# A change to a kernel

A Trainium2 kernel in raw Bass. Each change is traced through the code before it is run; then its result is given, and at the end why.

## The inputs

From the reference program:

~~~python
kernel_name = 'mk_adj_resnorm_d1_adj_1024_13214b'
_drawn_inputs = setup_inputs
def setup_inputs(seed: int = 0):
    np.random.seed(seed)
    _w = jnp.asarray
    def _rec_inputs():
        import jax
        import jax.numpy as jnp
        _gk = jax.random.key(seed)
        x = -0.000125 + 0.9999 * jax.random.normal(jax.random.fold_in(_gk, 1), (16, 1024, 1024), jnp.float32)
        _a = jax.random.bernoulli(jax.random.fold_in(_gk, 2), 0.03125, (16, 1024, 1024))
        _a = jnp.logical_or(_a, jnp.swapaxes(_a, -1, -2))
        _a = jnp.logical_or(_a, jnp.eye(1024, dtype=bool))
        _af = _a.astype(jnp.float32)
        _af = _af * jax.random.uniform(jax.random.fold_in(_gk, 3), (16, 1024, 1024), jnp.float32, 0.05, 0.999994)
        adj = _af
        return x, adj
    x, adj = _rec_inputs()
    def _L0_gnn_setup():
        import jax, jax.numpy as jnp
        import numpy as np
        B, N, H, E = (64, 512, 1024, 4)
        BN_EPS = 1e-05
        key = jax.random.key(seed)
        ks = jax.random.split(key, 6)
        x = jax.random.normal(ks[0], (B, N, H), dtype=jnp.float32)
        adj = jax.random.uniform(ks[1], (B, N, N), dtype=jnp.float32)
        stdv = 1.0 / np.sqrt(H)
        expert_w = jax.random.uniform(ks[2], (E, H, H), minval=-stdv, maxval=stdv, dtype=jnp.float32)
        r_std = 1.0 / np.sqrt(H)
        router_w = jax.random.uniform(ks[3], (H, E), minval=-r_std, maxval=r_std, dtype=jnp.float32)
        router_b = jax.random.uniform(ks[4], (E,), minval=-r_std, maxval=r_std, dtype=jnp.float32)
        bn_gamma = jnp.ones((E, H), dtype=jnp.float32)
        bn_beta = jnp.zeros((E, H), dtype=jnp.float32)
        return {'x': x, 'adj': adj, 'router_w': router_w, 'router_b': router_b, 'expert_w': expert_w, 'bn_gamma': bn_gamma, 'bn_beta': bn_beta}
    _L0_gnn_all = _L0_gnn_setup()
    _L0_gnn_in = {k: v for k, v in _L0_gnn_all.items() if k in ('router_w', 'router_b', 'expert_w', 'bn_gamma', 'bn_beta', )}
    del _L0_gnn_all
    return {
        "x": x,
        "adj": adj,
        "L0_gnn_router_w": _L0_gnn_in["router_w"],
        "L0_gnn_router_b": _L0_gnn_in["router_b"],
        "L0_gnn_expert_w": _L0_gnn_in["expert_w"],
        "L0_gnn_bn_gamma": _L0_gnn_in["bn_gamma"],
        "L0_gnn_bn_beta": _L0_gnn_in["bn_beta"],
    }
def setup_inputs(seed=0):
    import zlib
    import numpy as np
    out = dict(_drawn_inputs(seed))
    spreads = {'L0_gnn_bn_gamma': (1.0, 0.2), 'L0_gnn_bn_beta': (0.0, 0.1)}
    factors = {}
    for name, (base, spread) in spreads.items():
        noise = np.random.default_rng([zlib.crc32(name.encode()), seed]).standard_normal(out[name].shape)
        drawn = base * np.exp(spread * noise) if base else spread * noise
        out[name] = jnp.asarray(drawn.astype(out[name].dtype))
    for name, factor in factors.items():
        out[name] = (out[name] * factor).astype(out[name].dtype)
    return out
~~~

## The kernel

This version passes the check below. Parts that the changes do not touch are left out, as marked.

~~~python
from contextlib import ExitStack
import concourse.bass as bass
from concourse import mybir
F32 = mybir.dt.float32
F32R = mybir.dt.float32r
BF16 = mybir.dt.bfloat16
U32 = mybir.dt.uint32
ALU = mybir.AluOpType
ACT = mybir.ActivationFunctionType
AX_X = mybir.AxisListType.X
P = 128
BANK = 512
BN_EPS = 1e-5
LN_EPS = 1e-5
STEPS = 7
RUNS = 2
ALL = RUNS * STEPS
def graph_layer(nc, x, adj, router_w, router_b, expert_w, bn_gamma, bn_beta, y):
    B, N, H = x.shape
    E = router_w.shape[1]
    K = expert_w.shape[2]
    C = H // P
    HALF = N // 2
    HC = C // 2
    assert N == H == K and C == 8 and E == 4 and HALF == BANK
    SCORES = 8
    GB = 2 * E * C
    QUADRANT = 32
# ... lines 29 to 34 stand in the diff
    outT_blocks = outT.rearrange("b (i c p) (j n) -> b i j p c n", i=2, p=P, j=2)
    outT_units = outT.rearrange("b (c p) (j n) -> b j p c n", p=P, j=2)
    TILES = HALF // P
    x_units = x.rearrange("b (j t p) h -> (b j) p t h", j=2, p=P)
    y_units = y.rearrange("b (j t p) h -> (b j) p t h", j=2, p=P)
    with ExitStack() as whole:
        def sem(name):
            return whole.enter_context(nc.semaphore(name))
        def sb(name, shape, dt=F32):
            return whole.enter_context(nc.sbuf_tensor(name, shape, dt))
        KB = 1024
        at = -(-nc.sbuf_base // 32) * 32
        sb("region", [P, (200 * KB + at - nc.sbuf_base) // 4])
        ADJ, LSRC, ZT, SR, TR, OUT, RAW = (at + n * 32 * KB for n in range(7))
        def place(name, shape, offset, dt=F32):
            return nc.alloc_sbuf_tensor_at(name, shape, dt, offset=offset)
        adjT = place("adjT", [P, C, N], ADJ)
        L = [place(f"l{n}", [P, HC, HALF], LSRC + n * 8 * KB) for n in range(4)]
        zT = place("zT", [P, C, N], ZT)
        out = place("out", [P, C, N], OUT)
        s_hi = [place(f"s_hi{q}", [P, 2, HALF], SR + q * 8 * KB, F32R) for q in range(4)]
        s_lo = [place(f"s_lo{q}", [P, 2, HALF], SR + q * 8 * KB + 4 * KB, F32R) for q in range(4)]
        s_sum = [place(f"s_sum{q}", [P, 2, HALF], SR + q * 8 * KB + 4 * KB) for q in range(4)]
        t_hi = [place(f"t_hi{q}", [P, 2, HALF], TR + q * 8 * KB, F32R) for q in range(4)]
# ... lines 59 to 65 stand in the diff
        out_u = [place(f"out_u{s}", [P, C, HALF], o) for s, o in enumerate(SLOT_AT)]
        x_u = [place(f"x_u{s}", [P, TILES, H], o + 16 * KB) for s, o in enumerate(SLOT_AT)]
        x_last = [place(f"x_last{j}", [P, TILES, H], ADJ + j * 16 * KB) for j in range(2)]
        ones = sb("ones", [P, P])
        ident = sb("ident", [P, P])
        sums = sb("sums", [P, B, C, 3])
        junk = sb("junk", [P, N], BF16)
# ... lines 73 to 79 stand in the diff
        r_b = sb("r_b", [1, SCORES])
        quadrant_sums = sb("quadrant_sums", [P, H // QUADRANT])
        shares = sb("shares", [P, SCORES])
        scores = sb("scores", [1, SCORES])
# ... lines 84 to 88 left out
        ln_stats = place("ln_stats", [P, TILES, 2, 6], RAW)
        ln_var_eps = place("ln_var_eps", [P, TILES], RAW + 256)
        ln_mv = place("ln_mv", [P, TILES, 2], RAW + 320)
        ln_scale = [place(f"ln_scale{i}", [P, TILES], RAW + 384 + 32 * i) for i in range(SLOTS)]
# ... lines 93 to 100 stand in the diff
            return tile[:, chunks, j * HALF:(j + 1) * HALF]
        def part(tile, u):
            return tile[:, 2 * u:2 * u + 2, :]
# ... lines 104 to 110 stand in the diff
        l_in = [sem(f"l_in{n}") for n in range(4)]
        adj_in = [sem(f"adj_in{n}") for n in range(RAWS)]
        adj_first_in = [sem(f"adj_first_in{n}") for n in range(C - RAWS)]
        adj_turned = sem("adj_turned")
        combined = sem("combined")
# ... lines 116 to 122 stand in the diff
        out_stored = [sem(f"out_stored{n}") for n in range(4)]
        squared = sem("squared")
        bn_steps, bn_var, bn_inverse, bn_ready = (sem(n) for n in ("bn_steps", "bn_var", "bn_inverse", "bn_ready"))
        out_in = [sem(f"out_in{s}") for s in range(SLOTS)]
        x_in = [sem(f"x_in{s}") for s in range(SLOTS)]
        x_last_in = [sem(f"x_last_in{j}") for j in range(2)]
        y_last_stored = [sem(f"y_last_stored{j}") for j in range(2)]
        y_stored = [sem(f"y_stored{s}") for s in range(SLOTS)]
        relu_done, tile_turned, tile_added, ln_taken, ln_aggregated, ln_var, ln_inverse, ln_ready, y_ready = (
            sem(n) for n in ("relu_done", "tile_turned", "tile_added", "ln_taken", "ln_aggregated", "ln_var",
# ... lines 133 to 137 left out
        def combined_after(b, j, n):
            return b * 32 + (j // STEPS * 16 + n)
        ACT_FIRST, DVE_FIRST = 5, 3
        def act_evac_after(b, run, n):
            return b * 10 + (ACT_FIRST + 5 * run + n)
        def dve_evac_after(b, run, n):
            return b * 6 + (DVE_FIRST + 3 * run + n)
        def l_landed(b, run):
# ... lines 146 to 151 stand in the diff
                def load_adj(tile, src, landed):
# ... lines 153 to 172 stand in the diff
                def load_experts(b):
                    sp.wait_ge(chosen, b + 1)
                    sp.sem_inc(carried, 1)
# ... lines 176 to 183 stand in the diff
                    load_x(n, b + 1)
                with sp.Fori(0, B - 1) as b:
# ... lines 186 to 202 stand in the diff
                def load_out(graph, j, s):
                    sp.dma_start(out_u[s][:], outT_units[graph, j]).then_inc(out_in[s], 16)
                def load_rows(unit, s):
                    sp.dma_start(x_u[s][:], x_units[unit]).then_inc(x_in[s], 16)
                for n in range(4):
                    sp.wait_ge(out_stored[n], 16 * B)
                sp.wait_ge(lo_ready, splits_after(last, ALL - 1, 1))
# ... lines 210 to 225 left out
                with sp.Fori(0, UNITS // SLOTS - 1) as i:
                    for s in range(SLOTS):
                        sp.wait_ge(tile_turned, i * (SLOTS * TILES) + (2 + s + 1) * TILES)
                        load_out(i * 3 + (3 + s // 2), s % 2, s)
                        sp.wait_ge(y_stored[s], i * 16 + 16)
                        load_rows(i * SLOTS + (SLOTS + s), s)
            @block.gpsimd
            def _(pool):
                pool.memset(ones[:], 1.0).then_inc(const_ready, 1)
                pool.memset(ident[:], 0.0).then_inc(const_ready, 1)
                pool.wait_ge(const_ready, 2)
# ... lines 237 to 256 stand in the diff
                def inverse(unit, n):
                    pool.wait_ge(ln_var, unit + 1)
                    pool.tensor_tensor(ln_scale[n][:], ln_var_eps[:], minus_half[:, 0, 0:TILES],
                                       ALU.pow).then_inc(ln_inverse, 1)
                for j in range(2):
                    inverse(j, j)
                with pool.Fori(0, UNITS // SLOTS) as i:
                    for s in range(SLOTS):
                        inverse(i * SLOTS + (2 + s), s)
            @block.tensor
            def _(pe):
                pe.wait_ge(const_ready, 3)
                pe.wait_ge(gb_in, 32)
                pe.transpose(p_gb, gb_rows[:], ident[0:GB, 0:GB]).then_inc(gb_turned, 1)
                def pair(bank_set, step, u):
                    q = (2 * step + u) % 4
                    first, close = step % STEPS in (0, 1, 3) and u == 0, u == 1
                    for t in range(2):
                        for i in range(HC):
                            rows = slice(i * P, (i + 1) * P)
                            for n, (st, mv) in enumerate(((s_hi, t_hi), (s_hi, t_lo), (s_lo, t_hi))):
                                last = pe.matmul(acc[bank_set][:, i, :], st[q][:, t, rows], mv[q][:, t, :],
# ... lines 279 to 284 stand in the diff
                        if s == 0:
                            pe.wait_ge(dve_evac, dve_evac_after(b, run, 0))
                        if s == 1:
                            pe.wait_ge(act_evac, act_evac_after(b, run, 0))
                        if s == 3:
                            pe.wait_ge(dve_evac, dve_evac_after(b, run, 1))
                        if s in (2, 4, 5, 6):
                            pe.wait_ge(act_evac, act_evac_after(b, run, {2: 1, 4: 2, 5: 3, 6: 4}[s]))
                        for u in range(2):
# ... lines 294 to 320 stand in the diff
                    pe.wait_ge(relu_done, unit + 1)
                    for t in range(TILES):
                        pe.wait_ge(tile_added, unit * TILES + (t + 1))
                        for c in range(C):
                            last = pe.transpose(tile_ps[t][:, c * P:(c + 1) * P], rows_of(c, t), ident[:])
                        last.then_inc(tile_turned, 1)
                for j in range(2):
                    turn_unit(j, lambda c, t: out[:, c, j * HALF + t * P:j * HALF + (t + 1) * P])
                with pe.Fori(0, UNITS // SLOTS) as i:
                    for s in range(SLOTS):
# ... lines 331 to 343 stand in the diff
                    act.sem_inc(s, 16)
                def prepare(b, j, u):
                    b, j = b + j // ALL, j % ALL
                    run, s = divmod(j, STEPS)
                    q = (2 * j + u) % 4
                    r = zT if run else adjT
                    if s == 0:
                        act.wait_ge(l_in[0], l_landed(b, run))
                    elif s == 1:
                        act.wait_ge(l_in[1], l_landed(b, run))
# ... lines 354 to 385 left out
                def evacuate(b, j):
                    run, s = divmod(j, STEPS)
                    if s not in (0, 2, 3, 4, 6):
                        return
                    dest = out if run else zT
                    i2, j2 = {0: (0, 0), 2: (1, 0), 3: (1, 1), 4: (0, 1), 6: (0, 1)}[s]
                    if run and s != 6:
                        act.wait_ge(out_stored[2 * i2 + j2], b * 16 + 16)
                    if s == 6:
                        act.wait_ge(dve_evac, dve_evac_after(b, run, 2))
                    act.wait_ge(pairs_done, pairs_after(b, j, 1))
                    if run and s == 6:
                        act.sem_inc(carried, 1)
                        for c in range(HC):
                            last = act.activation(out[:, c, HALF:N], acc[(run + s) % 2][:, c, :], ACT.Copy,
                                                  accum_out=sums_of(b, c, 1))
# ... lines 402 to 439 stand in the diff
                        act.sem_inc(carried, 1)
                    for c in range(C):
                        last = act.activation(unit_out(c), unit_out(c), ACT.Relu,
                                              bias=shift[:, graph, c:c + 1], scale=scale[:, graph, c:c + 1])
                    last.then_inc(relu_done, 1)
                def normalise_and_store(unit, rows, n, dest, stored):
                    act.wait_ge(ln_ready, unit + 1)
                    for t in range(TILES):
                        last = act.activation(rows[:, t, :], rows[:, t, :], ACT.Identity,
# ... lines 449 to 476 left out
            def _(dve):
# ... lines 478 to 483 left out
                def turn_next(b, c):
                    turn(c, adj_raw[c % RAWS], (adj_in[c % RAWS], b * 256 + 64 * (c // RAWS + 2)))
                def prepare(b, j, u):
# ... lines 487 to 490 left out
                    r11, r12, r21, r22 = (quarter(r, i, jj, u) for i in range(2) for jj in range(2))
                    l11, l12, l21, l22 = (part(t, u) for t in L)
                    def combine(dest, a, c, op):
                        dve.tensor_tensor(dest, a, c, op).then_inc(combined, 1)
# ... lines 495 to 502 stand in the diff
                        base = 4 + 5 * u
                        if run == 0 and u == 0:
                            dve.wait_ge(adj_turned, b * C + C)
                        if run == 1 and u == 0:
                            dve.wait_ge(act_evac, act_evac_after(b, 0, 5))
                            dve.wait_ge(dve_evac, dve_evac_after(b, 0, 3))
                        combine(r11, r12, r11, ALU.subtract)
                        dve.wait_ge(combined, combined_after(b, j, 4))
# ... lines 511 to 526 left out
                def add_and_sum(b, first, half, other):
                    for c in range(HC):
                        dest = out[:, first + c, half * HALF:(half + 1) * HALF]
                        last = dve.scalar_tensor_tensor(out=dest, in0=dest, scalar=1.0, in1=other(c), op0=ALU.mult,
                                                        op1=ALU.add, accum_out=sums_of(b, first + c, half))
                    last.then_inc(dve_evac, 1)
                def add_product(b, j):
                    run, s = divmod(j, STEPS)
                    dest = quarter(out if run else zT, 0 if s == 1 else 1, 0)
                    dve.wait_ge(act_evac, act_evac_after(b, run, 1 if s == 1 else 2))
                    dve.wait_ge(pairs_done, pairs_after(b, j, 1))
                    if run:
                        add_and_sum(b, 0 if s == 1 else HC, 0, lambda c: acc[(run + s) % 2][:, c, :])
                    else:
                        dve.tensor_tensor(dest, dest, acc[(run + s) % 2][:], ALU.add).then_inc(dve_evac, 1)
                def add_c22(b, run):
                    tile = out if run else zT
                    dve.wait_ge(act_evac, act_evac_after(b, run, 4))
                    if run:
                        add_and_sum(b, HC, 1, lambda c: out[:, c, HALF:N])
                    else:
                        dve.tensor_tensor(quarter(tile, 1, 1), quarter(tile, 1, 1), quarter(tile, 0, 1),
                                          ALU.add).then_inc(dve_evac, 1)
# ... lines 550 to 556 stand in the diff
                    dve.tensor_reduce(quadrant_sums[:].rearrange("p (a k) -> p a k", a=2),
                                      free.rearrange("p a (k i) -> p a k i", i=QUADRANT), AX_X,
                                      ALU.add).then_inc(router_dve, 1)
                    dve.wait_ge(router_dve, b * 5 + 3)
                    dve.tensor_tensor(weighted, r_w[:].rearrange("p k e -> p e k"),
                                      quadrant_sums[:].unsqueeze(1).to_broadcast([P, SCORES, H // QUADRANT]),
# ... lines 563 to 571 stand in the diff
                    dve.max(best[:], scores[:]).then_inc(router_dve, 1)
                    dve.wait_ge(router_dve, b * 5 + 5)
                    dve.sem_inc(carried, 1)
                    dve.max_index(best_at[:], best[:], scores[:]).then_inc(chosen, 1)
# ... lines 576 to 617 stand in the diff
                    dve.wait_ge(bn_steps, done[0])
# ... lines 619 to 624 stand in the diff
                    then(dve.tensor_reduce(per_count[:], is_expert[:], AX_X, ALU.add))
                    then(dve.tensor_scalar(per_count[:], per_count[:], float(N), 1.0, ALU.mult, ALU.max))
                    then(dve.reciprocal(per_count[:], per_count[:]))
                def batch_norm_factors(n):
                    chunks = PARTS[n]
                    dve.wait_ge(squared, (B - 1) * C + (n + 1) * HC + 1)
                    dve.wait_ge(act_evac, act_evac_after(B - 1, 1, 5))
                    products = bn_scratch[:, 0:E * B * HC]
                    by_expert = products.rearrange("p (e b c) -> p e b c", e=E, b=B)
                    of_graph = is_expert[:].unsqueeze(3).to_broadcast([P, E, B, HC])
                    count_of = per_count[:].unsqueeze(2).to_broadcast([P, E, HC])
                    then(dve.tensor_tensor(sums[:, :, chunks, 0], sums[:, :, chunks, 0], sums[:, :, chunks, 1], ALU.add))
                    for m, moment in ((0, mean), (2, var)):
                        total = sums[:, :, chunks, m]
                        then(dve.tensor_tensor(by_expert, total.unsqueeze(1).to_broadcast([P, E, B, HC]),
                                               of_graph, ALU.mult))
                        then(dve.tensor_reduce(moment[:], by_expert.rearrange("p e b c -> p e c b"), AX_X, ALU.add))
                        then(dve.tensor_tensor(moment[:], moment[:], count_of, ALU.mult))
                    then(dve.tensor_tensor(mean_sq[:], mean[:], mean[:], ALU.mult))
                    then(dve.tensor_tensor(var[:], var[:], mean_sq[:], ALU.subtract))
                    dve.tensor_scalar(var[:], var[:], BN_EPS, None, ALU.add).then_inc(bn_var, 1)
                    dve.wait_ge(bn_inverse, n + 1)
                    then(dve.tensor_tensor(var[:], var[:], gamma_beta[:, 0, :, chunks], ALU.mult))
                    then(dve.tensor_tensor(mean[:], mean[:], var[:], ALU.mult))
                    then(dve.tensor_tensor(mean[:], gamma_beta[:, 1, :, chunks], mean[:], ALU.subtract))
                    by_graph = products.rearrange("p (b c e) -> p b c e", e=E, b=B)
                    expert_of = is_expert[:].rearrange("p e b -> p b e").unsqueeze(2).to_broadcast([P, B, HC, E])
                    for table, own in ((var, scale), (mean, shift)):
                        then(dve.tensor_tensor(by_graph, expert_of,
                                               table[:].rearrange("p e c -> p c e").unsqueeze(1).to_broadcast([P, B, HC, E]),
# ... lines 655 to 667 stand in the diff
                    for t in range(TILES):
                        dve.wait_ge(tile_turned, unit * TILES + (t + 1))
                        dve.tensor_tensor(rows[:, t, :], rows[:, t, :], tile_ps[t], ALU.add).then_inc(tile_added, 1)
                        dve.wait_ge(tile_added, unit * TILES + (TILES + t + 1))
                        for half in range(2):
                            last = dve.bn_stats(ln_stats[:, t, half, :], rows[:, t, half * BANK:(half + 1) * BANK])
                        last.then_inc(ln_taken, 1)
                    dve.wait_ge(ln_taken, unit * TILES + TILES)
                    dve.sem_inc(carried, 1)
                    for t in range(TILES):
                        last = dve.bn_aggr(ln_mv[:, t, :], ln_stats[:, t].rearrange("p a s -> p (a s)"))
# ... lines 679 to 703 left out
~~~

## The check

Each version is built for the chip and then run in the instruction-level simulator with its race detector on. The run must end, and the outputs must be finite and agree with the reference within bounds. A version can fail by a data race, a semaphore race, a deadlock, NaN or inf, wrong values, a read of memory that it has not written, or a refusal by the build. The simulator fills memory that was never written with NaN and refuses most reads of bytes that still belong to an earlier tile.

## Change 1, to the kernel above

~~~diff
--- before.py
+++ after.py
@@ -29,6 +29,7 @@
     QUADS = P // QUADRANT
     RAWS = 2
     adj_blocks = adj.rearrange("b (c i r) (j m) -> b c j r i m", i=QUADS, r=QUADRANT, j=QUADS)
+    x_rows = x.rearrange("b (c p) (i h) -> b c p i h", p=P, i=2)
     x_blocks = x.rearrange("b (j c r) (i h) -> b i j r c h", j=QUADS, r=QUADRANT, i=2)
     w_blocks = expert_w.rearrange("e (j t p) (i k) -> e i j p t k", j=2, p=P, i=2)
     outT = nc.dram_tensor("outT_scratch", (B, K, N), F32, kind="Internal").ap()
@@ -59,7 +60,7 @@
         t_lo = [place(f"t_lo{q}", [P, 2, HALF], TR + q * 8 * KB + 4 * KB, F32R) for q in range(4)]
         t_sum = [place(f"t_sum{q}", [P, 2, HALF], TR + q * 8 * KB + 4 * KB) for q in range(4)]
         adj_raw = [place(f"adj_raw{i}", [P, QUADS, N // QUADS], RAW + i * 4 * KB) for i in range(RAWS)]
-        adj_first = [place(f"adj_first{i}", [P, QUADS, N // QUADS], OUT + i * 4 * KB) for i in range(C - RAWS)]
+        adj_first = [place(f"adj_first{i}", [P, QUADS, N // QUADS], ZT + i * 4 * KB) for i in range(C - RAWS)]
         bn_scratch = place("bn_scratch", [P, 2 * KB], RAW)
         SLOT_AT = (LSRC, ZT, SR, TR, ADJ, OUT)
         SLOTS = len(SLOT_AT)
@@ -73,7 +74,7 @@
         scale, shift = sb("scale", [P, B, C]), sb("shift", [P, B, C])
         choice = sb("choice", [1, B])
         choice_all = sb("choice_all", [P, B])
-        gb_rows = place("gb_rows", [GB, P], ZT)
+        gb_rows = place("gb_rows", [GB, P], RAW)
         gamma_beta = sb("gamma_beta", [P, 2, E, C])
         minus_half = sb("minus_half", [P, E, HC])
         r_w = sb("r_w", [P, H // QUADRANT, SCORES])
@@ -93,8 +94,9 @@
         ln_shift = [place(f"ln_shift{i}", [P, TILES], RAW + 640 + 32 * i) for i in range(SLOTS)]
         acc = [whole.enter_context(nc.psum_tensor(f"acc{i}", [P, HC, BANK], F32)) for i in range(2)]
         tile_ps = [acc[t // 2][:, 2 * (t % 2):2 * (t % 2) + 2, :].rearrange("p a b -> p (a b)") for t in range(4)]
-        p_scores = acc[1][0:1, HC - 1, 0:SCORES]
-        p_gb = acc[1][:, 0, 0:GB]
+        p_first_scores = acc[1][0:1, HC - 1, 0:SCORES]
+        p_scores = acc[0][0:1, HC - 1, 0:SCORES]
+        p_gb = acc[0][:, 0, 0:GB]
         p_choice = acc[0][:, HC - 1, 0:B]
         def quarter(tile, i, j, u=None):
             chunks = slice(i * HC, (i + 1) * HC) if u is None else slice(i * HC + 2 * u, i * HC + 2 * u + 2)
@@ -104,7 +106,7 @@
         def sums_of(b, c, k):
             return sums[:, bass.ds(b, 1), c, k:k + 1].rearrange("p a b -> p (a b)")
         L11, L12, L21, L22 = L
-        xs = quarter(zT, 0, 1)
+        xs = quarter(out, 0, 1)
         const_ready = sem("const_ready")
         carried = sem("carried")
         gb_in, gb_turned, router_in = sem("gb_in"), sem("gb_turned"), sem("router_in")
@@ -116,7 +118,7 @@
         hi_ready, lo_ready = sem("hi_ready"), sem("lo_ready")
         pairs_done = sem("pairs_done")
         act_evac, dve_evac = sem("act_evac"), sem("dve_evac")
-        x_added = sem("x_added")
+        x_summed, x_sums_joined = sem("x_summed"), sem("x_sums_joined")
         shares_ready, scored, router_dve = sem("shares_ready"), sem("scored"), sem("router_dve")
         scores_read, chosen, choice_noted, choice_spread = (sem(n) for n in (
             "scores_read", "chosen", "choice_noted", "choice_spread"))
@@ -146,6 +148,11 @@
             return b * 80 + (64 if run == 0 else 80)
         PARTS = [slice(HC, C), slice(0, HC)]
         UNITS = 2 * (B - 1)
+        def load_x_block(queue, n, b):
+            i, half = n // 2, n % 2
+            for j in range(QUADS):
+                queue.dma_start(L[n][j * QUADRANT:(j + 1) * QUADRANT],
+                                x_blocks[b, i, j][:, half * HC:(half + 1) * HC, :]).then_inc(l_in[n], 16)
         with nc.Block() as block:
             @block.sync
             def _(sp):
@@ -153,20 +160,15 @@
                     for j in range(QUADS):
                         sp.dma_start(tile[j * QUADRANT:(j + 1) * QUADRANT], src[j]).then_inc(landed, 16)
                 def load_x(n, b):
-                    i, half = n // 2, n % 2
-                    for j in range(QUADS):
-                        sp.dma_start(L[n][j * QUADRANT:(j + 1) * QUADRANT],
-                                     x_blocks[b, i, j][:, half * HC:(half + 1) * HC, :]).then_inc(l_in[n], 16)
+                    load_x_block(sp, n, b)
                 for c in range(RAWS):
                     load_adj(adj_raw[c], adj_blocks[0, c], adj_in[c])
-                for c in range(RAWS, HC):
+                for c in range(RAWS, C):
                     load_adj(adj_first[c - RAWS], adj_blocks[0, c], adj_first_in[c - RAWS])
-                load_x(0, 0)
-                load_x(1, 0)
-                for c in range(HC, C):
-                    load_adj(adj_first[c - RAWS], adj_blocks[0, c], adj_first_in[c - RAWS])
-                load_x(2, 0)
-                load_x(3, 0)
+                for j in range(QUADS):
+                    sp.dma_start(r_w[j * QUADRANT:(j + 1) * QUADRANT, :, 0:E],
+                                 router_w.rearrange("(k r) e -> r k e", r=QUADRANT)).then_inc(router_in, 16)
+                sp.dma_start(r_b[:, 0:E], router_b.rearrange("(a e) -> a e", a=1)).then_inc(router_in, 16)
                 def load_next_adj(b, c):
                     sp.wait_ge(adj_turned, b * C + (C + c - 1))
                     load_adj(adj_raw[c % RAWS], adj_blocks[b + 1, c], adj_in[c % RAWS])
@@ -176,8 +178,6 @@
                     e = sp.value_load(best_at[0:1, 0:1], min_val=0, max_val=E - 1)
                     for n, step in ((0, 3), (2, 4), (3, 5), (1, 6)):
                         sp.wait_ge(lo_ready, splits_after(b, step, 1))
-                        if n == 2:
-                            sp.wait_ge(x_added, b * 6 + 6)
                         sp.dma_start(L[n][:], w_blocks[e, n // 2, n % 2]).then_inc(l_in[n], 16)
                 def load_next_x(b, n, step):
                     sp.wait_ge(lo_ready, splits_after(b, STEPS + step, 1))
@@ -186,17 +186,21 @@
                     for c in range(RAWS):
                         load_next_adj(b, c)
                     load_experts(b)
-                    for c in (2, 3, 4):
-                        load_next_adj(b, c)
                     load_next_x(b, 0, 3)
+                    load_next_adj(b, 2)
+                    load_next_adj(b, 3)
+                    load_next_x(b, 2, 4)
+                    load_next_adj(b, 4)
                     load_next_adj(b, 5)
-                    load_next_x(b, 2, 4)
+                    load_next_x(b, 3, 5)
                     load_next_adj(b, 6)
-                    load_next_x(b, 3, 5)
                     load_next_adj(b, 7)
                     load_next_x(b, 1, 6)
                 last = B - 1
                 load_experts(last)
+                for n, table in enumerate((bn_gamma, bn_beta)):
+                    sp.dma_start(gb_rows[n * E * C:(n + 1) * E * C, :],
+                                 table.rearrange("e (c p) -> (e c) p", p=P)).then_inc(gb_in, 16)
                 sp.wait_ge(lo_ready, splits_after(last, 6, 1))
                 for j in range(2):
                     sp.dma_start(x_last[j][:], x_units[2 * last + j]).then_inc(x_last_in[j], 16)
@@ -237,20 +241,23 @@
                 pool.affine_select(out=ident[:], in_=ident[:], compare_op=ALU.not_equal, fill=1.0, base=0,
                                    pattern=[[-1, P]], channel_multiplier=1).then_inc(const_ready, 1)
                 pool.memset(minus_half[:], -0.5).then_inc(const_ready, 1)
-                with pool.Fori(0, B) as b:
-                    pool.wait_ge(l_in[0], l_landed(b, 0))
-                    pool.wait_ge(l_in[1], l_landed(b, 0))
-                    for u in range(2):
-                        pool.tensor_tensor(part(xs, u), part(L11, u), part(L12, u), ALU.add).then_inc(x_added, 1)
-                    pool.wait_ge(x_added, b * 6 + 2)
-                    pool.tensor_tensor(part(xs, 0), part(xs, 0), part(xs, 1), ALU.add).then_inc(x_added, 1)
-                    pool.wait_ge(x_added, b * 6 + 3)
-                    pool.tensor_tensor(xs[:, 0, :], xs[:, 0, :], xs[:, 1, :], ALU.add).then_inc(x_added, 1)
-                    pool.wait_ge(combined, combined_after(b, 0, 4))
-                    pool.wait_ge(x_added, b * 6 + 4)
-                    pool.tensor_tensor(xs[:, 1:3, :], part(L21, 0), part(L21, 1), ALU.add).then_inc(x_added, 1)
-                    pool.wait_ge(x_added, b * 6 + 5)
-                    pool.tensor_tensor(xs[:, 1, :], xs[:, 1, :], xs[:, 2, :], ALU.add).then_inc(x_added, 1)
+                def sum_rows(b, c, into, landed):
+                    if landed is not None:
+                        pool.wait_ge(x_summed, landed)
+                        pool.sem_inc(carried, 1)
+                        pool.dma_start(into, x_rows[b, c], accum_op=ALU.add).then_inc(x_summed, 16)
+                    else:
+                        pool.dma_start(into, x_rows[b, c]).then_inc(x_summed, 16)
+                pool.wait_ge(l_in[0], 64)
+                for c in range(C):
+                    sum_rows(0, c, xs[:, 2 * (c % 2):2 * (c % 2) + 2, :], c // 2 * 32 if c > 1 else None)
+                with pool.Fori(0, B - 1) as b:
+                    pool.wait_ge(shares_ready, b + 1)
+                    pool.wait_ge(out_stored[1], b * 16 + 16)
+                    pool.wait_ge(squared, b * C + 1)
+                    pool.sem_inc(carried, 1)
+                    for c in range(C):
+                        sum_rows(b + 1, c, xs[:, 0:2, :], b * 128 + (128 + 16 * c) if c else None)
                 for n in range(len(PARTS)):
                     pool.wait_ge(bn_var, n + 1)
                     pool.tensor_tensor(var[:], var[:], minus_half[:], ALU.pow).then_inc(bn_inverse, 1)
@@ -279,6 +286,8 @@
                                                  start=(first and t == 0 and n == 0),
                                                  stop=(close and t == 1 and n == 2), skip_group_check=True)
                     last.then_inc(pairs_done, 1)
+                def no_more(s, u):
+                    pass
                 def run_of(b, run, before_pair):
                     for s in range(STEPS):
                         bank_set = (run + s) % 2
@@ -294,27 +303,30 @@
                             before_pair(s, u)
                             pe.wait_ge(lo_ready, splits_after(b, run * STEPS + s, u))
                             pair(bank_set, run * STEPS + s, u)
-                def graph(b, spread):
-                    def score(s, u):
-                        if (s, u) == (2, 1):
-                            pe.wait_ge(shares_ready, b + 1)
-                            pe.wait_ge(dve_evac, dve_evac_after(b, 0, 1))
-                            pe.matmul(p_scores, ones[:, 0:1], shares[:], start=True, stop=True).then_inc(scored, 1)
-                        if (s, u) == (3, 0):
-                            pe.wait_ge(scores_read, b + 1)
-                    def spread_choice(s, u):
-                        if spread and (s, u) == (2, 1):
-                            pe.wait_ge(choice_noted, B + 1)
-                            pe.wait_ge(dve_evac, dve_evac_after(b, 1, 1))
-                            pe.matmul(p_choice, ones[0:1, :], choice[:], start=True, stop=True).then_inc(choice_spread, 1)
-                        if spread and (s, u) == (3, 0):
-                            pe.wait_ge(bn_steps, 2)
-                    run_of(b, 0, score)
-                    run_of(b, 1, spread_choice)
-                pe.wait_ge(bn_steps, 1)
+                def score(b, run, of, place):
+                    def between(s, u):
+                        if (s, u) == (4, 1):
+                            pe.wait_ge(shares_ready, of + 1)
+                            pe.wait_ge(act_evac, act_evac_after(b, run, 3))
+                            pe.matmul(place, ones[:, 0:1], shares[:], start=True, stop=True).then_inc(scored, 1)
+                        if (s, u) == (5, 0):
+                            pe.wait_ge(scores_read, of + 1)
+                    return between
+                def spread_choice(s, u):
+                    if (s, u) == (2, 1):
+                        pe.wait_ge(choice_noted, B + 1)
+                        pe.wait_ge(gb_in, 32)
+                        pe.wait_ge(dve_evac, dve_evac_after(B - 1, 1, 1))
+                        pe.matmul(p_choice, ones[0:1, :], choice[:], start=True, stop=True)
+                        pe.transpose(p_gb, gb_rows[:], ident[0:GB, 0:GB]).then_inc(choice_spread, 1)
+                    if (s, u) == (3, 0):
+                        pe.wait_ge(bn_steps, 2)
+                pe.wait_ge(const_ready, 3)
+                run_of(0, 0, score(0, 0, 0, p_first_scores))
                 with pe.Fori(0, B - 1) as b:
-                    graph(b, False)
-                graph(B - 1, True)
+                    run_of(b, 1, score(b, 1, b + 1, p_scores))
+                    run_of(b + 1, 0, no_more)
+                run_of(B - 1, 1, spread_choice)
                 pe.wait_ge(act_evac, act_evac_after(B, 0, 0))
                 pe.wait_ge(dve_evac, dve_evac_after(B, 0, 0))
                 def turn_unit(unit, rows_of):
@@ -331,13 +343,8 @@
                         turn_unit(i * SLOTS + (2 + s), lambda c, t: out_u[s][:, c, t * P:(t + 1) * P])
             @block.scalar
             def _(act):
-                for n, table in enumerate((bn_gamma, bn_beta)):
-                    act.dma_start(gb_rows[n * E * C:(n + 1) * E * C, :],
-                                  table.rearrange("e (c p) -> (e c) p", p=P)).then_inc(gb_in, 16)
-                for j in range(QUADS):
-                    act.dma_start(r_w[j * QUADRANT:(j + 1) * QUADRANT, :, 0:E],
-                                  router_w.rearrange("(k r) e -> r k e", r=QUADRANT)).then_inc(router_in, 16)
-                act.dma_start(r_b[:, 0:E], router_b.rearrange("(a e) -> a e", a=1)).then_inc(router_in, 16)
+                for n in range(4):
+                    load_x_block(act, n, 0)
                 act.sem_inc(act_evac, ACT_FIRST)
                 act.sem_inc(squared, 1)
                 for s in out_stored:
@@ -402,38 +409,56 @@
                         last.then_inc(act_evac, 1)
                         return
                     act.activation(quarter(dest, i2, j2), acc[(run + s) % 2][:], ACT.Copy).then_inc(act_evac, 1)
-                def take_squares(b, half):
-                    for n in range(HC):
-                        c = half * HC + n
-                        act.wait_ge(squared, b * C + ((1 - half) * HC + n + 1))
-                        act.sem_inc(carried, 1)
-                        act.activation(junk[:], out[:, c, :], ACT.Square,
-                                       accum_out=sums_of(b, c, 2)).then_inc(squared, 1)
-                def step(b, j, more, store):
+                def square(b, n):
+                    act.wait_ge(squared, b * C + (n + 1))
+                    act.sem_inc(carried, 1)
+                    c = (n + HC) % C
+                    act.activation(junk[:], out[:, c, :], ACT.Square, accum_out=sums_of(b, c, 2)).then_inc(squared, 1)
+                def store(b, half):
+                    for j2 in range(2):
+                        n = 2 * half + j2
+                        act.dma_start(outT_blocks[b, half, j2], quarter(out, half, j2)).then_inc(out_stored[n], 16)
+                def step(b, j):
                     evacuate(b, j)
-                    if more or j + 2 < ALL:
-                        prepare(b, j + 2, 1)
-                    if more or j + 3 < ALL:
-                        prepare(b, j + 3, 0)
+                    prepare(b, j + 2, 1)
+                    if j == ALL - 1:
+                        act.wait_ge(dve_evac, dve_evac_after(b, 1, 3))
+                        square(b, 0)
+                    elif j < 3 and not isinstance(b, int):
+                        square(b - 1, 2 * j + 2)
+                    prepare(b, j + 3, 0)
                     if j == STEPS + 5:
                         act.wait_ge(dve_evac, dve_evac_after(b, 1, 3))
-                        if store:
-                            for j2 in (1, 0):
-                                act.dma_start(outT_blocks[b, 1, j2], quarter(out, 1, j2)).then_inc(out_stored[2 + j2], 16)
-                        take_squares(b, 1)
-                    if j == STEPS + 6:
+                        store(b, 1)
+                    if j == ALL - 1:
+                        square(b, 1)
                         act.wait_ge(act_evac, act_evac_after(b, 1, 5))
-                        if store:
-                            for j2 in (0, 1):
-                                act.dma_start(outT_blocks[b, 0, j2], quarter(out, 0, j2)).then_inc(out_stored[j2], 16)
-                        take_squares(b, 0)
+                        store(b, 0)
+                    elif j < 3 and not isinstance(b, int):
+                        square(b - 1, 2 * j + 3)
                 for j, u in ((0, 0), (0, 1), (1, 0), (1, 1), (2, 0)):
                     prepare(0, j, u)
+                for j in range(STEPS):
+                    step(0, j)
                 with act.Fori(0, B - 1) as b:
-                    for j in range(ALL):
-                        step(b, j, True, True)
-                for j in range(ALL):
-                    step(B - 1, j, False, False)
+                    for j in range(STEPS, ALL):
+                        step(b, j)
+                    for j in range(STEPS):
+                        step(b + 1, j)
+                last = B - 1
+                for j in range(STEPS, ALL):
+                    evacuate(last, j)
+                    if j + 2 < ALL:
+                        prepare(last, j + 2, 1)
+                    if j + 3 < ALL:
+                        prepare(last, j + 3, 0)
+                    if j == STEPS + 5:
+                        act.wait_ge(dve_evac, dve_evac_after(last, 1, 3))
+                        for n in range(HC):
+                            square(last, n)
+                act.wait_ge(act_evac, act_evac_after(last, 1, 5))
+                for n in range(HC, C):
+                    square(last, n)
                 def relu(unit_out, graph, landed=None):
                     if landed is not None:
                         act.wait_ge(*landed)
@@ -495,8 +520,6 @@
                     if s == 1:
                         dve.wait_ge(l_in[2], l_landed(b, run))
                         dve.wait_ge(l_in[3], l_landed(b, run))
-                        if run == 0 and u == 0:
-                            dve.wait_ge(x_added, b * 6 + 2)
                         combine(l11, l11, l21, ALU.subtract)
                         combine(l21, l21, l22, ALU.add)
                     if s == 2:
@@ -550,7 +573,10 @@
                 def share_out(b):
                     two, free = xs[:, 0:2, :], xs[:, 2:4, :]
                     weighted = xs[:, 0, 0:SCORES * (H // QUADRANT)].rearrange("p (e k) -> p e k", e=SCORES)
-                    dve.wait_ge(x_added, b * 6 + 6)
+                    dve.wait_ge(x_summed, b * 128 + 128)
+                    if isinstance(b, int):
+                        dve.tensor_tensor(two, two, free, ALU.add).then_inc(x_sums_joined, 1)
+                        dve.wait_ge(x_sums_joined, 1)
                     dve.transpose(free.rearrange("p a (k i) -> p a k i", i=QUADRANT),
                                   two.rearrange("p a (k i) -> p a k i", i=QUADRANT)).then_inc(router_dve, 1)
                     dve.wait_ge(router_dve, b * 5 + 2)
@@ -563,9 +589,9 @@
                                       ALU.mult).then_inc(router_dve, 1)
                     dve.wait_ge(router_dve, b * 5 + 4)
                     dve.tensor_reduce(shares[:], weighted, AX_X, ALU.add).then_inc(shares_ready, 1)
-                def choose(b):
+                def choose(b, place):
                     dve.wait_ge(scored, b + 1)
-                    dve.scalar_tensor_tensor(out=scores[:], in0=p_scores, scalar=1.0 / N, in1=r_b[:],
+                    dve.scalar_tensor_tensor(out=scores[:], in0=place, scalar=1.0 / N, in1=r_b[:],
                                              op0=ALU.mult, op1=ALU.add).then_inc(scores_read, 1)
                     dve.wait_ge(scores_read, b + 1)
                     dve.sem_inc(carried, 1)
@@ -576,42 +602,49 @@
                     dve.wait_ge(chosen, b + 1)
                     dve.tensor_copy(choice[0:1, bass.ds(b, 1)], best_at[0:1, 0:1]).then_inc(choice_noted, 1)
                     dve.sem_inc(router_dve, 1)
-                def step(b, j, more):
+                def step(b, j):
+                    turning = STEPS < j < STEPS + 5
                     if j % STEPS in (1, 5):
                         add_product(b, j)
-                    if more or j + 2 < ALL:
-                        prepare(b, j + 2, 1)
+                    prepare(b, j + 2, 1)
+                    if turning:
+                        turn_next(b, 2 * (j - STEPS - 1))
                     if j % STEPS == 4:
                         add_c22(b, j // STEPS)
-                    if more or j + 3 < ALL:
-                        prepare(b, j + 3, 0)
-                    if j == 0:
-                        share_out(b)
-                    if j == 1:
-                        choose(b)
-                    if more and 5 <= j < 5 + C:
-                        turn_next(b, j - 5)
+                    prepare(b, j + 3, 0)
+                    if turning:
+                        turn_next(b, 2 * (j - STEPS - 1) + 1)
+                    if j == STEPS + 2:
+                        share_out(b + 1)
+                    if j == STEPS + 3:
+                        choose(b + 1, p_scores)
                 for c in range(HC):
                     turn(c, adj_raw[c] if c < RAWS else adj_first[c - RAWS],
                          (adj_in[c], 64) if c < RAWS else (adj_first_in[c - RAWS], 64))
                 prepare(0, 0, 0)
                 prepare(0, 0, 1)
-                dve.wait_ge(gb_turned, 1)
-                dve.tensor_copy(gamma_beta[:].rearrange("p g e c -> p (g e c)"), p_gb).then_inc(bn_steps, 1)
                 for c in range(HC, C):
                     turn(c, adj_first[c - RAWS], (adj_first_in[c - RAWS], 64))
                 prepare(0, 1, 0)
                 prepare(0, 1, 1)
-                dve.wait_ge(router_in, (QUADS + 1) * 16)
-                for e in range(E, SCORES):
-                    dve.tensor_copy(r_w[:, :, e:e + 1], r_w[:, :, E - 1:E])
-                    last = dve.tensor_copy(r_b[:, e:e + 1], r_b[:, E - 1:E])
-                last.then_inc(router_dve, 1)
                 prepare(0, 2, 0)
+                for j in range(STEPS):
+                    step(0, j)
+                    if j == 2:
+                        dve.wait_ge(router_in, (QUADS + 1) * 16)
+                        for e in range(E, SCORES):
+                            dve.tensor_copy(r_w[:, :, e:e + 1], r_w[:, :, E - 1:E])
+                            last = dve.tensor_copy(r_b[:, e:e + 1], r_b[:, E - 1:E])
+                        last.then_inc(router_dve, 1)
+                        share_out(0)
+                    if j == 3:
+                        choose(0, p_first_scores)
                 with dve.Fori(0, B - 1) as b:
-                    for j in range(ALL):
-                        step(b, j, True)
-                done = [1]
+                    for j in range(STEPS, ALL):
+                        step(b, j)
+                    for j in range(STEPS):
+                        step(b + 1, j)
+                done = [0]
                 def then(instruction):
                     done[0] += 1
                     instruction.then_inc(bn_steps, 1)
@@ -619,6 +652,7 @@
                 def experts_of_graphs():
                     dve.wait_ge(choice_spread, 1)
                     then(dve.tensor_copy(choice_all[:], p_choice))
+                    then(dve.tensor_copy(gamma_beta[:].rearrange("p g e c -> p (g e c)"), p_gb))
                     for e in range(E):
                         last = dve.tensor_scalar(is_expert[:, e, :], choice_all[:], float(e), None, ALU.is_equal)
                     then(last)
@@ -655,13 +689,19 @@
                                                ALU.mult))
                         then(dve.tensor_reduce(own[:, :, chunks], by_graph, AX_X, ALU.add))
                     dve.sem_inc(bn_ready, 1)
-                for j in range(ALL):
-                    step(B - 1, j, False)
+                for j in range(STEPS, ALL):
+                    if j % STEPS in (1, 5):
+                        add_product(B - 1, j)
+                    if j + 2 < ALL:
+                        prepare(B - 1, j + 2, 1)
+                    if j % STEPS == 4:
+                        add_c22(B - 1, 1)
+                    if j + 3 < ALL:
+                        prepare(B - 1, j + 3, 0)
                     if j == STEPS + 1:
                         experts_of_graphs()
-                    if j == ALL - 1:
-                        batch_norm_factors(0)
-                        batch_norm_factors(1)
+                batch_norm_factors(0)
+                batch_norm_factors(1)
                 dve.sem_inc(tile_added, TILES)
                 def add_and_measure(unit, rows, landed, n):
                     dve.wait_ge(*landed)
~~~

### Trace

1. The hunks, in the diff's order.
- Views: adds `x_rows`, a DRAM view `b c p i h`.
- Places: `adj_first` moves from OUT to ZT; `gb_rows` moves from ZT to RAW.
- PSUM names: `p_first_scores` takes the old place in `acc[1]`; `p_scores` and `p_gb` move to `acc[0]`.
- `xs` moves from zT to out; `x_added` gives way to `x_summed` and `x_sums_joined`.
- `load_x_block` is a shared helper taking a queue.
- SP: first x loads are taken out; all adj chunks and `r_w`, `r_b` are loaded there; the `x_added` wait goes; the load order in the loop changes; the `gb_rows` loads (`gb_in`) are added after `load_experts(last)`.
- Pool: adds over L are replaced by accumulating DMAs `sum_rows` into `xs`.
- PE: `no_more`, `score(b, run, of, place)`, a `spread_choice` that also transposes gb, and a loop rotated by one run.
- ACT: the loads of gb and the router leave; x blocks for graph 0 are loaded; squares and stores are rescheduled.
- DVE: the `x_added` wait goes, `share_out`/`choose` move to the previous graph's second run, turning moves, and the gb copy goes to `experts_of_graphs`.

2. Moved constants. Who now fills `gb_rows`, and who waits for it? The ACT block loses its loop of two `act.dma_start(gb_rows[...]).then_inc(gb_in, 16)`. The only printed producer is now on SP, after `load_experts(last)`: two DMAs, total 32. The waits: the new one in `spread_choice`, `pe.wait_ge(gb_in, 32)`, and whichever older ones remain. The old start of the PE block reads
`pe.wait_ge(const_ready, 3)`, `pe.wait_ge(gb_in, 32)`, `pe.transpose(p_gb, gb_rows[:], ident[0:GB, 0:GB]).then_inc(gb_turned, 1)`.
The question is whether a hunk removes these.

3. Line numbers settle it. One hunk covers old lines 237 to 256, the next PE hunk begins at old line 279. Counting from 257 (`def inverse`): `@block.tensor` is 266, `def _(pe)` 267, the const wait 268, the `gb_in` wait 269, the transpose 270, `def pair` 271. The first hunk maps 257 to 264 and the second 279 to 286: the shift is +7 at both ends, so nothing between them changed. The new line `pe.wait_ge(const_ready, 3)` before `run_of(0, 0, ...)` is an addition, and the old three lines still come first.

4. Trip at the start of PE. `const_ready` reaches 3 after the Pool's memsets and `affine_select`. Then PE stands at `gb_in >= 32` with `gb_in` at 0. SP must finish everything before its gb loads. SP loads adj and the router, enters `Fori(0, B - 1)`, and at b = 0 runs `load_next_adj(0, 0)` (adj_turned 7) and `load_next_adj(0, 1)` (adj_turned 8). DVE turns all eight chunks before its first step, so both can be met. Next is `load_experts(0)`, whose first line is `sp.wait_ge(chosen, b + 1)`, i.e. `chosen >= 1`.

5. Who gives `chosen` its first increment? DVE, in `choose(0, p_first_scores)`: `dve.wait_ge(scored, b + 1)`, so `scored >= 1`. That comes only from `pe.matmul(place, ones[:, 0:1], shares[:], ...).then_inc(scored, 1)` in `score`, at (4, 1) of `run_of(0, 0, ...)`, behind the PE's initial wait. DVE does not even get that far: `step(0, 1)` calls `add_product`, with `dve.wait_ge(pairs_done, ...)`, and `pairs_done` also comes only from PE's `pair`. ACT's `evacuate(0, 0)` waits for `pairs_done` likewise.
So PE waits for SP's gb loads, SP for `chosen`, DVE for PE. A closed cycle on every schedule, unless another producer of `gb_in` exists. The left-out lines lie mostly in tile declarations, in small helpers, in ACT's `prepare` and tail, in SP's tail and in DVE; no printed line there increments `gb_in`, and SP's and ACT's tails are later than the cycle anyway.

6. Could something fail earlier than the stall? The Pool's DMAs for graph 0: c = 0 and 1 write `xs[:, 0:2]` and `xs[:, 2:4]` without accumulation; c = 2 and 3 wait for `x_summed >= 32`, which needs both first DMAs whole; c = 4, 5 wait for 64, which needs four; c = 6, 7 wait for 96. Each accumulation starts after the earlier one on its bytes. The Trainium skill's DMA page puts accumulation on GpSimd and asks for the earlier DMA's semaphore to be waited for; both hold.

7. `adj_first` in ZT: 6 tiles of 4 KiB, 24 KiB within 32 KiB, offsets 0 to 24 KiB of ZT. `xs` is in OUT, so the first-graph sum does not meet the raw adj. zT is first written by ACT's evacuation after `pairs_done`, which never comes. No early conflict there.

8. `x_blocks` on ACT: sixteen DMAs into L, 64 on each `l_in[n]`, the same amount as before, and only the queue changes. The first combines wait for it as `l_landed` says. `r_w` and `r_b` carry (4 + 1) × 16 = 80 on `router_in`, as `(QUADS + 1) * 16` asks. These close.

9. `gb_rows` at RAW shares bytes with `adj_raw[0]`. Had PE's leftover transpose run, it would have read raw adj bytes; but its wait never ends, so it is not met. The removed DVE wait on `gb_turned` leaves the signal unused, which by itself blocks nothing.

10. Operand legality: `p_gb` is 128 partitions by 64 fp32 in a bank of `acc[0]`; the DVE copy reads PSUM once; `x_rows[b, c]` is [128, 2, 512], matching the two chunks of `xs`. The SP gb copies are plain, same-dtype DMAs. No reason for an operand refusal appears.

11. Weighing: the stall in steps 3 to 5 is certain on every schedule and comes before the first matmul pair. The races conceivable later in the rotated loop lie beyond it. The expected outcome is a hang with PE at `gb_in >= 32`, SP at `chosen >= 1`, and DVE and ACT at `pairs_done`.

Verdict before the run: it deadlocks (chance of passing: 3 in 100).

### Result

The version deadlocked.

~~~text
DeadlockException: Deadlock detected!
simulate(): machine quiescent with 19 timeline(s) still parked — deadlock:
  core 0 I-215: parked on SemWait { wait: SyncWait { sync_type: semaphore, id: 130, ant_name: Some("chosen"), wait_mode: sem_ge_reg, wait_value: None, wait_reg: Some("SP_tmp_169") }, receive_overhead_ns: 0 }
  core 0 I-2745: parked on SemWait { wait: SyncWait { sync_type: semaphore, id: 118, ant_name: Some("combined"), wait_mode: sem_ge_imm, wait_value: Some(6), wait_reg: None }, receive_overhead_ns: 8 }
  core 0 I-3986: parked on SemWait { wait: SyncWait { sync_type: semaphore, id: 121, ant_name: Some("pairs_done"), wait_mode: sem_ge_imm, wait_value: Some(1), wait_reg: None }, receive_overhead_ns: 7 }
[cut]
~~~

## Trying a fix

Steps 3 to 5 found the stall: SP's I-215 is the wait on `chosen`; other printed lines stop at `combined` 6 and `pairs_done` 1, and the message is cut. PE's leftover `gb_in` wait and transpose must go, since `spread_choice` now does that work. Behind it lies a second printed fault. `first` restarts sums only at steps 0, 1 and 3, so step 5 adds to step 3's sum in the odd steps' bank set. `score` at (4, 1) writes that set with `start=True`, destroying values and clearing bits that step 5 needs. Evacuating step 3 does not free the sum. The set is free only between step 1's `dve_evac` and step 3, so scoring belongs at (2, 1), with `share_out` and `choose` two steps earlier.

~~~diff
--- before.py
+++ after.py
@@ -273,7 +273,4 @@
             @block.tensor
             def _(pe):
-                pe.wait_ge(const_ready, 3)
-                pe.wait_ge(gb_in, 32)
-                pe.transpose(p_gb, gb_rows[:], ident[0:GB, 0:GB]).then_inc(gb_turned, 1)
                 def pair(bank_set, step, u):
                     q = (2 * step + u) % 4
@@ -306,9 +303,9 @@
                 def score(b, run, of, place):
                     def between(s, u):
-                        if (s, u) == (4, 1):
+                        if (s, u) == (2, 1):
                             pe.wait_ge(shares_ready, of + 1)
-                            pe.wait_ge(act_evac, act_evac_after(b, run, 3))
+                            pe.wait_ge(dve_evac, dve_evac_after(b, run, 1))
                             pe.matmul(place, ones[:, 0:1], shares[:], start=True, stop=True).then_inc(scored, 1)
-                        if (s, u) == (5, 0):
+                        if (s, u) == (3, 0):
                             pe.wait_ge(scores_read, of + 1)
                     return between
@@ -615,7 +612,7 @@
                     if turning:
                         turn_next(b, 2 * (j - STEPS - 1) + 1)
-                    if j == STEPS + 2:
+                    if j == STEPS:
                         share_out(b + 1)
-                    if j == STEPS + 3:
+                    if j == STEPS + 1:
                         choose(b + 1, p_scores)
                 for c in range(HC):
@@ -631,5 +628,5 @@
                 for j in range(STEPS):
                     step(0, j)
-                    if j == 2:
+                    if j == 0:
                         dve.wait_ge(router_in, (QUADS + 1) * 16)
                         for e in range(E, SCORES):
@@ -638,5 +635,5 @@
                         last.then_inc(router_dve, 1)
                         share_out(0)
-                    if j == 3:
+                    if j == 1:
                         choose(0, p_first_scores)
                 with dve.Fori(0, B - 1) as b:
~~~

PE reaches its first pair after the later `const_ready` wait, so the cycle opens. Scores then use a bank set already evacuated and restarted by step 3, as in the passing version. `share_out` at steps 0 and `STEPS` comes before PE's (2, 1), and `choose` follows one step later, so DVE should not wait on a blocked pair. The risks are left-out waits in `prepare` and `turn`, and races among the moved buffers in the rotated loop. Chance of passing: 77 in 100.

The patched version failed with a data race.

~~~text
RaceCondition: Single-core race (core 0)
READ(minus_half) without proper synchronization with prior op WRITE(minus_half) which is Pool instruction #9, but this READ is only synchronized with Pool instructions through #8.
Prior Instruction I-616 :  PL Memset out=[dt.float32@minus_half_set:[[16, 128], [1, 16]]] mode=Const constant=3204448256  update:S[const_ready]++1
Current Instruction I-730 :  PL TensorTensor wait:S[bn_var]>=1 out=[dt.float32@var_set:[[16, 128], [1, 16]]] in=[dt.float32@var_set:[[16, 128], [1, 16]], dt.float32@minus_half_set:[[16, 128], [1, 16]]] op=AluOpType.pow  update:S[bn_inverse]++1
~~~

### A second try, on top of the first

The first stall no longer shows, and a fault that it hid does. `minus_half` is set by Pool's I-616, the memset that carries `const_ready` to 4: two memsets, `affine_select`, then this one. Pool's I-730, the first `ALU.pow` after `bn_var`, reads it, but is synchronised only through Pool instruction 8, while the memset is 9. Before change 1, Pool waited in its loop for its own later `x_added` increments, which also covered the memset. The change replaced those adds by DMAs and took that cover away; `x_summed`, `shares_ready` and `bn_var` count no completion of the memset. Program order alone is not enough. Pool needs a wait for `const_ready` at 4. Placed after the memset, it also covers `inverse`, the other printed reader.

~~~diff
--- before.py
+++ after.py
@@ -242,4 +242,5 @@
                                    pattern=[[-1, P]], channel_multiplier=1).then_inc(const_ready, 1)
                 pool.memset(minus_half[:], -0.5).then_inc(const_ready, 1)
+                pool.wait_ge(const_ready, 4)
                 def sum_rows(b, c, into, landed):
                     if landed is not None:
~~~

The four printed Pool increments bring `const_ready` to exactly 4 with no help from another engine, so the new wait ends and every later read of `minus_half` follows the memset. PE still waits for 3. The run had reached the first `pow`, so what remains is the second half of the factors and the normalising tail, which change 1 hardly touches. Values have not been compared yet, and another lost cover in the tail is the main risk. Chance of passing: 85 in 100.

The patched version passed the check.

The run confirms that both stops are gone and the outputs agree with the reference; the patched version was not run on a chip. The patch cures the faults, but returns scoring to the earlier (2, 1), giving up the change's later point; no run tested that move alone. The first try's "free only between step 1's `dve_evac` and step 3" is false: the set is free again after step 5's evacuation. `gb_turned` remains, unused.

## Why change 1 failed

A wait kept in place needs a producer that can still be reached. In the passing kernel ACT issued the two gb loads as the first work of its block, behind no printed wait, which protected PE's opening lines.

A second rule comes from the code of `pair`: a bank set whose sum a later step continues is not free once it has been copied out. Scoring at (2, 1), before step 3 restarts the odd steps' set, had kept this rule.

A third comes from the check: Pool's later read of its own write needs a wait or an explicit drain that covers the write's completion. Here both Pool instructions cover the same partitions, so no core reads what a different core wrote. No run here shows that a chip would read `minus_half` too early; for this pair the added wait is shown only to satisfy the check.

A chip would hang at the first fault too: the Trainium skill's debugging page names an unsatisfiable set of semaphore waits as a usual cause of hangs. The second fault would give wrong sums on a chip without an error, by the skill's PSUM page.

The trace in hindsight. The forecast of a deadlock was right, and steps 3 to 5 decided it. Two details are likely false. Step 5 stops DVE at "`step(0, 1)` calls `add_product`", and step 11 has "DVE and ACT at `pairs_done`". Each `pair` increments once, so the u = 1 waits of `add_product` and `evacuate` need at least 2; a wait for 1 fits the earlier `prepare(0, 2, 0)`. The wait for `combined` is likely ACT's. The bodies of `prepare` and `pairs_after` are partly left out, so the engine assignment is inferred.

The trace missed two later faults. Step 11 speaks only of races in the rotated loop, but scoring at (4, 1) already destroys a sum in `run_of(0, 0, ...)`, and the lost cover of `minus_half` lies after Pool's loop. Step 9 is false in one point: PE's leftover transpose stands behind `gb_in >= 32`, so it could run only after both loads had filled `gb_rows`, and it would not have read raw adj bytes.

To carry over. When a load moves to a later place or another queue, find every remaining wait on its semaphore, unchanged lines included, and check that the new producer can be reached without work from an engine held at such a wait. When a scratch result moves to another step, check that no later step continues the sum in its bank. When waits are removed, check which other writes they had covered.
